# A change to a kernel

A Trainium2 kernel in raw Bass. Each change is traced through the code before it is run; then its result is given, and at the end why.

## The inputs

From the reference program:

~~~python
kernel_name = 'mk_prb_d2_jaxref_r4_67f8dc'
~~~

The reference program's inputs, by name, type and shape:

~~~text
L0_attn_x: float32 [4, 1024, 512]
L0_attn_l_q1: float32 [8]
L0_attn_l_k1: float32 [8]
L0_attn_l_q2: float32 [8]
L0_attn_l_k2: float32 [8]
L0_attn_wq: float32 [1024, 512]
L0_attn_wk: float32 [1024, 512]
L0_attn_wv: float32 [512, 512]
L0_attn_wo: float32 [512, 512]
L0_ffn_W1: float32 [2048, 512]
L0_ffn_W2: float32 [512, 2048]
L0_ffn_W3: float32 [2048, 512]
L1_attn_Wr: float32 [512, 512]
L1_attn_Wf: float32 [512, 512]
L1_attn_Wc: float32 [512, 512]
L1_attn_Wo: float32 [512, 512]
L1_attn_ln_scale: float32 [512]
L1_ffn_router_w: float32 [64, 512]
L1_ffn_w_gate: float32 [64, 512, 192]
L1_ffn_w_up: float32 [64, 512, 192]
L1_ffn_w_down: float32 [64, 192, 512]
~~~

## The kernel

This version passes the check below. Parts that the changes do not touch are left out, as marked.

~~~python
import concourse.bass as bass
from concourse import mybir
from collections import deque
from contextlib import ExitStack
import math
import numpy as np
F32 = mybir.dt.float32
F32R = mybir.dt.float32r
BF16 = mybir.dt.bfloat16
I32 = mybir.dt.int32
ALU = mybir.AluOpType
ACT = mybir.ActivationFunctionType
AX = mybir.AxisListType
P = 128
D = 512
KT = D // P
S = 1024
NT = S // P
# ... lines 19 to 21 left out
E = 64
TOPK = 8
CAP = 128
# ... lines 25 to 29 left out
MASKED = -1e30
ROW = D + E
# ... lines 32 to 35 left out
def hadamard_w2(nc, W2T, had, w2p):
    NC = HID // P
    PIECES = 4
# ... lines 39 to 42 left out
    with ExitStack() as ctx:
        def sb(name, shape, dt=F32):
            return ctx.enter_context(nc.sbuf_tensor(name, shape, dt))
        def sem(name):
            return ctx.enter_context(nc.semaphore(name))
# ... lines 48 to 55 left out
        s_in, s_c, s_h = [sem(f"had_in{i}") for i in range(PIECES)], sem("had_const"), sem("had_hr")
        s_sum, s_dif, s_dif2 = sem("had_sum"), sem("had_dif"), sem("had_dif_pool")
# ... lines 58 to 164 left out
def layer0(nc, x, wqk, wvT, woT, lam, w1T, w3T, w2p, ident_d, mask_d, v_d, split_d, rec_w, ln_scale, gates_d, mv_d, x2, batches):
    STEPS = HEADS * NT
# ... lines 167 to 169 left out
    with ExitStack() as ctx:
        def sb(name, shape, dt=F32):
            return ctx.enter_context(nc.sbuf_tensor(name, shape, dt))
        def pb(name, shape):
            return ctx.enter_context(nc.psum_tensor(name, shape, F32))
        def sem(name):
            return nc.alloc_semaphore(name)
# ... lines 177 to 185 left out
        w1 = sb("w_gate", [P, 2, 2, KT, P], F32R)
        w3 = sb("w_up", [P, 2, 2, KT, P], F32R)
        w2 = sb("w_down", [P, 4, 2, D], F32R)
# ... lines 189 to 197 left out
        Y = sb("layer_sum", [P, NT, D])
        OT = sb("outT", [P, 2 * P])
        ident = sb("ident_sb", [P, P])
        fold = sb("fold", [P, DH])
        identb = sb("identb", [P, P], BF16)
        mask = sb("maskb", [P, P], BF16)
# ... lines 204 to 220 left out
        s_c, s_cast, s_half_set, s_prime, s_fold = (sem("z_" + n) for n in ("const", "cast", "half", "prime", "fold"))
# ... lines 222 to 233 left out
        s_scf, s_max, s_exp = sem("z_sc_filled"), sem("z_max"), sem("z_exp")
# ... lines 235 to 366 left out
        def both(v):
# ... lines 368 to 402 left out
        with nc.Block() as block:
            @block.sync
            def _(sp):
# ... lines 406 to 418 left out
                def load_halves(v):
                    kind, b, a, c = v
                    first = piece[kind, 0, a, c]
                    sem_, count = halves_stored(v)
# ... lines 423 to 511 left out
            def _(dve):
# ... lines 513 to 544 left out
                        ins = dve.scalar_tensor_tensor(Q[:, r, 1, c], gbank("P", b, h, q), 0.125,
                                                       Q[:, r, 0, c].bitcast(F32), ALU.mult, ALU.subtract)
                    else:
                        ins = dve.tensor_tensor(K[:, r, 1, c], gbank("P", b, h, q), K[:, r, 0, c].bitcast(F32), ALU.subtract)
                    ins.then_inc(s_gbfree, 1)
                for b, i, hb, s in phases():
# ... lines 551 to 556 left out
                    if b is not None:
# ... lines 558 to 562 left out
                        if g is not None:
                            h = g // 4
                            dve.wait_ge(s_ox, b * GROUPS + g + 1)
                            if h % 2 == 0:
                                at = (b, 16 * (h // 2) + g % 4 * 2 + 1, 2) if h else (b - 1, STEPS + g % 4 * 2 + 1, 2)
# ... lines 568 to 581 left out
                                dve.scalar_tensor_tensor(hf[:, u % 2, :], sg[:, :], 1.0, gbank("GU", b, i), ALU.add, ALU.mult)\
# ... lines 583 to 586 left out
                                dve.tensor_tensor(hf[:, u % 2, :], hf[:, u % 2, :], gbank("GU", b, i), ALU.mult)\
# ... lines 588 to 710 left out
            def _(act):
# ... lines 712 to 745 left out
                for b, i, hb, s in phases():
# ... lines 747 to 770 left out
                    if b is not None:
# ... lines 772 to 780 left out
                        if pair_at(i):
                            at = (b, i - 1) if i % 16 else (b, i - 9) if i > 16 else (b - 1, STEPS + 7)
# ... lines 783 to 819 left out
            def _(pe):
# ... lines 821 to 840 left out
                def gate_up(b, i):
                    u = i // 2
                    m, half = unit(u)
# ... lines 844 to 893 left out
                def scores(b, i):
# ... lines 895 to 898 left out
                    done = b * STEPS + i - (1 if 1 <= j < 4 else 0)
# ... lines 900 to 913 left out
                for b, i, hb, s in phases():
# ... lines 915 to 964 left out
                            project(b, *proj_at(i))
# ... lines 966 to 976 stand in the diff
    FP = FE // FJ
# ... lines 978 to 980 left out
    with ExitStack() as ctx:
        def sb(name, shape, dt=F32):
            return ctx.enter_context(nc.sbuf_tensor(name, shape, dt))
        def pb(name, shape):
            return ctx.enter_context(nc.psum_tensor(name, shape, F32))
        def sem(name):
            return nc.alloc_semaphore("y_" + name)
        PP = pb("proj_ps", [P, 2, D])
        TT = pb("rows_ps", [P, 2, D])
        XP = pb("xt_ps", [P, D])
# ... lines 991 to 997 stand in the diff
        W_fc = sb("w_fc", [P, 2, 2, 2, KT, P], F32R)
        W_r = sb("w_r", [P, 2, 2, KT, P], F32R)
        xT = [sb("t_xT_hi", [P, KT, S], F32R), sb("t_xT_lo", [P, KT, S], F32R)]
        F = sb("forget", [P, 2, GC, S])
        C = sb("cell", [P, 2, GC, S])
        FU = sb("forget_up", [P, GC, S])
        diff = sb("scan_diff", [P, GC, S // 2])
        R = sb("read_gate", [P, KT, S])
        Z = sb("gated", [P, 2, 2, KT, P], F32R)
# ... lines 1007 to 1013 stand in the diff
        mv = sb("t_mv", [P, batches, NT, 2])
# ... lines 1015 to 1034 stand in the diff
        wgu = sb("e_gate_up", [P, 2, 2, KT * FE])
        wd = sb("e_down", [FP, 2, FJ * D])
        xg = sb("e_rows", [P, XG, ROW])
        eT = sb("e_xT", [P, 2, D])
        sg = sb("e_silu", [P, 2, FE])
        hm = sb("e_hidden", [P, 2, FE])
# ... lines 1041 to 1047 stand in the diff
        s_tst = [[sem(f"xn_stored{p}_{t}") for t in range(NT)] for p in range(2)]
        s_mv_in, s_var, s_root, s_shift, s_xn = (sem(n) for n in ("mv_in", "var", "root", "shift", "xn"))
        s_again = [sem(f"xn_again{t}") for t in range(4)]
# ... lines 1051 to 1059 stand in the diff
        s_sq, s_sqs, s_ms, s_mean, s_msq, s_rroot = (sem(n) for n in ("square", "sq_sum", "ms", "mean", "msq", "rms"))
        s_z, s_zh, s_zl = sem("gated"), sem("gated_high"), sem("gated_low")
# ... lines 1062 to 1066 left out
        def route_ops():
            for b in range(batches):
                for i in range(NT + 1):
# ... lines 1070 to 1087 stand in the diff
        def stream():
            yield ("router",), 0
# ... lines 1090 to 1096 left out
            for o in range(batches + 1):
# ... lines 1098 to 1105 left out
                if o < batches:
                    for w in range(2):
                        for c in range(2):
                            for h in range(2):
# ... lines 1110 to 1117 stand in the diff
                    yield ("sums", o - 1, 1), 0.9
                    yield ("rms", o - 1), 0
                    yield ("zsplit", o - 1, 0), 0
                    yield ("zsplit", o - 1, 1), 0
# ... lines 1122 to 1127 left out
                if o < batches:
# ... lines 1129 to 1140 left out
                    if o == batches - 1:
                        yield ("gap",), 20.0
                        yield ("due", o, 1), 0
        def schedule():
            todo, route = deque(stream()), deque(route_ops())
# ... lines 1146 to 1153 stand in the diff
            while todo or n < E:
                s = len(made)
                e = n if started is not None and s >= started and n < E else None
                items, scan_now, route_now = [], [], []
                if e is not None:
                    n += 1
                left = sum(c for _, c in todo)
                allowed = left / max(1, E - 3 - (n - 1)) if e is not None else 0.0
                dve = 0.9 if e is not None else 0.0
                spent = 0.0
# ... lines 1164 to 1170 stand in the diff
                        forced = v[1:] not in done
                        assert (v[1], v[2]) in done or (v[1], v[2]) in gates_at, v
                        while scans and (v[1], v[2]) not in done:
                            x = scans.popleft()
# ... lines 1175 to 1199 left out
                if gates and (gates[0][0] + gates[0][1] == 0 or previous(gates[0]) in done):
                    gates_at[gates[0]] = s
                    items.append(("gates",) + gates.popleft())
                busy = busy + allowed - spent if e is not None else 0.0
                items += [v for at, v in later if at <= s]
                later = [(at, v) for at, v in later if at > s]
                room = min(room, 1.0) + (min(spent + 6.2 - dve, 5.0) if e is not None else (spent if spent else 3.0) - dve)
                while room > 0:
                    took = False
                    if route:
                        v, cost = route[0]
# ... lines 1211 to 1243 stand in the diff
                        room -= scan_cost(x[2])
                        took = True
                        if x[2] == SCAN_OPS - 1:
                            done[x[0], x[1]] = s
# ... lines 1248 to 1250 left out
                for og in [og for og in done if og in asked and og not in zmul_wait]:
                    zmul_wait[og] = True
# ... lines 1253 to 1258 left out
        for e, items, _, _ in plan:
# ... lines 1260 to 1286 left out
        def level(g, k, odd):
            h = 1 << k
            at = (2 * h if odd else h) - 1
# ... lines 1290 to 1296 left out
        with nc.Block() as block:
            @block.sync
            def _(sp):
# ... lines 1300 to 1305 left out
                def load_fc(o, c):
# ... lines 1307 to 1310 left out
                    sp.dma_start(W_fc[:, c % 2].rearrange("p a b k n -> p (a b k n)").bitcast(F32),
                                 gates_d[c][:, 0:4 * D]).then_inc(s_wfc[c % 2], 16)
                def load_r(o, c):
# ... lines 1314 to 1317 left out
                    sp.dma_start(W_r[:, c % 2].rearrange("p b k n -> p (b k n)").bitcast(F32),
                                 gates_d[c][:, 4 * D:6 * D]).then_inc(s_wr[c % 2], 16)
                def load_again(o, t):
# ... lines 1321 to 1323 left out
                    sp.dma_start(xn[:, t % 4, :], tile_rows(table, TURNS[o], t)[:, 0:D]).then_inc(s_again[t % 4], 16)
# ... lines 1325 to 1329 left out
                def load_down(n):
                    if n >= 2:
                        sp.wait_ge(s_y, n - 1)
                    sp.dma_start(wd[:, n % 2, :], w_down[n].rearrange("(p j) n -> p (j n)", j=FJ)).then_inc(s_wd[n % 2], 16)
                sp.dma_start(mv[:, :, :, :].rearrange("p b t n -> p b (t n)"), mv_d.rearrange("b p n -> p b n")).then_inc(s_mv_in, 16)
                for t in range(NT):
# ... lines 1336 to 1343 stand in the diff
                sp.dma_start(table[T:T + P, :], zero).then_inc(s_pad, 16)
                sp.dma_start(out[T:T + P, :], zero[:, 0:D]).then_inc(s_pad, 16)
                for e, items, _, _ in plan:
# ... lines 1347 to 1351 left out
                    for v in items:
                        if v[0] == "head":
                            b, t = v[1:]
                            sp.wait_ge(s_xn, b * NT + t + 1)
                            sp.dma_start(tile_rows(table, b, t)[:, 0:D], x_tile(b, t)).then_inc(s_tst[b % 2][t], 16)
# ... lines 1357 to 1387 left out
                            load_again(v[1], v[2] + 4)
# ... lines 1389 to 1410 stand in the diff
                                      xT[0][:, :, t * P:(t + 1) * P].bitcast(F32), ALU.subtract).then_inc(s_ttl, 1)
# ... lines 1412 to 1445 left out
                def mean_squares(o):
# ... lines 1447 to 1449 left out
                    dve.tensor_scalar(rms[:, :], MS[:, 0:NT], 1.0 / D, RMS_EPS, ALU.mult, ALU.add).then_inc(s_mean, 1)
# ... lines 1451 to 1455 left out
                def route(v):
                    kind, b = v[0], v[1] if len(v) > 1 else None
                    if kind == "top":
                        i = b * NT + v[2]
                        if v[2] == 0:
                            dve.wait_ge(s_lg, b + 1)
                        if v[2] < NT:
                            dve.max(top[:, i, :], L[:, i, :]).then_inc(s_top, 1)
                        if v[2]:
                            dve.wait_ge(s_top, i)
                            dve.match_replace(rest[:, i - 1, :], top[:, i - 1, :], L[:, i - 1, :], -3.0e38).then_inc(s_rest, 1)
# ... lines 1467 to 1481 stand in the diff
                    if kind == "topsum":
                        dve.wait_ge(s_sum, 2)
                        dve.tensor_reduce(den[:, :], ex[:, :, :], AX.X, ALU.add).then_inc(s_sum, 1)
                    if kind == "den":
                        dve.wait_ge(s_sum, 3)
# ... lines 1487 to 1543 stand in the diff
                        dve.tensor_copy(wt[:, e % 4:e % 4 + 1], xg[:, e % XG, D + e:D + e + 1]).then_inc(s_wt, 1)
                    ahead, cost = 0, 0.0
                    while e is not None and ahead < len(scans) and cost < 1.6:
                        cost += scan_cost(scans[ahead][2])
# ... lines 1548 to 1550 left out
                    if e is not None:
                        dve.wait_ge(s_sg, e + 1)
                        dve.tensor_tensor(hm[:, e % 2, :], sg[:, e % 2, :], GU[:, FE:2 * FE], ALU.mult).then_inc(s_hm, 1)
                    for v in items:
                        if v[0] == "head" and v[1] == batches - 1:
                            low_rows(v, v[2])
                        if v[0] == "keep":
                            b = v[1]
                            dve.wait_ge(s_co, b + 1)
                            dve.tensor_copy(L[:, b * NT:(b + 1) * NT, :], CO[:, :].rearrange("p (t e) -> p t e", e=E)).then_inc(s_lg, 1)
# ... lines 1561 to 1579 left out
            def _(pool):
# ... lines 1581 to 1588 left out
                def gates(o, g):
# ... lines 1590 to 1594 left out
                    for k in range(LV - 1):
# ... lines 1596 to 1599 left out
                        pool.tensor_tensor(FU[:, :, base:base + (S >> (k + 1))], level(g, k, False)[0], level(g, k, True)[0],
                                           ALU.mult).then_inc(s_fl, 1)
# ... lines 1602 to 1607 left out
                def scatter(n):
# ... lines 1609 to 1611 left out
                    pool.indirect_dma_start(out, bass.IndirectOffsetOnAxis(slots[:, n:n + 1], 0), ys[:, n % 3, :], None,
                                            compute_op=ALU.add).then_inc(s_chain, 16)
                for b in range(batches):
                    head_root(b)
                opened = False
# ... lines 1617 to 1623 stand in the diff
                            for t in range(NT):
# ... lines 1625 to 1632 left out
                    for v in items:
                        if v[0] == "router":
                            pool.wait_ge(s_wh, 1)
                            pool.tensor_tensor(rw[:, 1].rearrange("p k n -> p (k n)"), xn[:, 0, :],
# ... lines 1637 to 1643 stand in the diff
                                .then_inc(s_gate, 1)
                        if v[0] == "gates":
                            gates(*v[1:])
                        if v[0] == "square":
                            o, g = v[1:]
                            pool.wait_ge(s_sq, 2 * o + g + 1)
                            pool.tensor_tensor(F[:, g, 0, :], F[:, g, 0, :], F[:, g, 1, :], ALU.add).then_inc(s_sqs, 1)
# ... lines 1651 to 1659 left out
                        if v[0] == "yadd":
# ... lines 1661 to 1664 left out
                            pool.dma_start(tile_rows(out, TURNS[o], 4 * q, 4).rearrange("(t p) n -> p t n", p=P), Y[:, q],
                                           accum_op=ALU.add).then_inc(s_chain, 16)
# ... lines 1667 to 1670 left out
            def _(act):
# ... lines 1672 to 1684 left out
                def item(v):
                    if v[0] == "router":
                        act.wait_ge(s_w, 16)
                        act.activation(rw[:, 0].rearrange("p k n -> p (k n)"), xn[:, 0, :], ACT.Copy).then_inc(s_wh, 1)
# ... lines 1689 to 1696 left out
                    if v[0] == "logit":
# ... lines 1698 to 1701 left out
                        act.activation(Y[0:E, h, 0, :], RT[0:E, :], ACT.Copy).then_inc(s_rows, 1)
# ... lines 1703 to 1708 stand in the diff
                    if v[0] == "turn":
                        high_rows(v, v[2])
                    if v[0] == "proj":
                        _, o, w, c, h = v
                        act.wait_ge(s_ppf, pp[v] + 1)
                        half = slice(h * D, (h + 1) * D)
# ... lines 1715 to 1735 left out
                    if v[0] == "zsplit":
# ... lines 1737 to 1740 left out
                        act.activation(Z[:, t % 2, 0], gated_tile(t), ACT.Copy).then_inc(s_zh, 1)
                    if v[0] == "outp":
                        o, t = v[1:]
# ... lines 1744 to 1750 stand in the diff
                def rows_out(n):
                    act.wait_ge(s_xp, n + 1)
                    act.activation(eT[:, n % 2, :], XP[:, :], ACT.Copy).then_inc(s_eT, 1)
                def y_out(n):
# ... lines 1755 to 1758 left out
                    act.activation(ys[:, n % 3, :], YP[:, :], ACT.Copy, scale=wt[:, n % 4:n % 4 + 1]).then_inc(s_ys, 1)
                act.wait_ge(s_c, 48)
                for e, items, _, _ in plan:
                    if e == 0:
                        rows_out(0)
                    if e is not None:
                        act.wait_ge(s_gu, e + 1)
                        act.activation(sg[:, e % 2, :], GU[:, 0:FE], ACT.Silu).then_inc(s_sg, 1)
# ... lines 1767 to 1778 left out
                y_out(E - 1)
# ... lines 1780 to 1786 stand in the diff
                        pe.wait_ge(*((s_ttl, low[u] + 1) if u in low else (s_tth, tt[u] + 1)))
                    for k in range(KT):
                        ins = pe.transpose(rows_bank(v)[:, k * P:(k + 1) * P], tile[:, k * P:(k + 1) * P], ident[:, :])
# ... lines 1790 to 1797 left out
                def item(v, turned):
# ... lines 1799 to 1802 left out
                    if v[0] == "logit":
# ... lines 1804 to 1806 left out
                        if 2 * b + h:
                            pe.wait_ge(s_rows, 2 * b + h)
# ... lines 1809 to 1820 left out
                    if v[0] == "cols":
                        b = v[1]
                        pe.wait_ge(s_rows, 2 * b + 2)
                        if b:
                            pe.wait_ge(s_lg, b)
# ... lines 1826 to 1843 stand in the diff
                        turn(v, xn[:, t % 4, :])
                    if v[0] == "proj":
# ... lines 1846 to 1850 left out
                        dst = open_bank(v)
# ... lines 1852 to 1866 left out
                    if v[0] == "outp":
# ... lines 1868 to 1871 left out
                        dst = open_bank(v)
# ... lines 1873 to 1911 left out
                for e, items, _, _ in plan:
# ... lines 1913 to 1925 left out
                    means += sum(v[0] == "rms" for v in items)
                    if e is not None:
                        hidden_turn(e, means)
# ... lines 1929 to 1935 stand in the diff
        return nc.dram_tensor(name, shape, F32, kind="Internal").ap()
# ... lines 1937 to 1939 left out
    gates_d = scratch("gates_split", (KT, P, 8 * D))
    mv_d = scratch("ln2_moments", (batches, P, 2 * NT))
    table = scratch("token_table", (T + P, ROW))
    hadamard_w2(nc, W2T, had, w2p)
    with nc.cleanup_on_exit():
# ... lines 1945 to 1951 stand in the diff
    import concourse.bacc as _bacc
    from concourse.bass_utils import run_bass_kernel_spmd as _run
    a = {k: np.asarray(v) for k, v in inputs.items()}
    f32 = np.float32
    x = a["L0_attn_x"]
    B, _, _ = x.shape
    T = B * S
# ... lines 1959 to 1964 left out
    ident = np.eye(P, dtype=f32)
    query, key = np.arange(P)[:, None], np.arange(2 * P)[None]
    mask = np.concatenate([np.where(key > query + P * t, MASKED, 0.0) for t in range(2)], 1).astype(f32)
# ... lines 1968 to 1975 stand in the diff
        "wvT": by_partition(a["L0_attn_wv"].T),
        "woT": by_partition(a["L0_attn_wo"].T),
        "lam": np.broadcast_to(lam, (P,) + lam.shape),
        "w1T": a["L0_ffn_W1"].T,
# ... lines 1980 to 1985 left out
        "ln_scale": a["L1_attn_ln_scale"].reshape(KT, P).T,
        "rwT": by_partition(np.concatenate([rw, rw], 0).T),
# ... lines 1988 to 1994 stand in the diff
    for name, v in arrays.items():
        v = np.ascontiguousarray(v)
        sent[f"in_{name}_dram"] = v
        args[name] = nc.dram_tensor(f"in_{name}_dram", v.shape, mybir.dt.from_np(v.dtype), kind="ExternalInput").ap()
# ... lines 1999 to 2002 left out
~~~

## The check

Each version is built for the chip and then run in the instruction-level simulator with its race detector on. The run must end, and the outputs must be finite and agree with the reference within bounds. A version can fail by a data race, a semaphore race, a deadlock, NaN or inf, wrong values, a read of memory that it has not written, or a refusal by the build. The simulator fills memory that was never written with NaN and refuses most reads of bytes that still belong to an earlier tile. The race detector takes semaphore waits and drains, with what follows from them, as order. Queue order serves between TensorE's matmuls and transposes, except in the row-tile case below; on another engine it does not order a compute instruction's write after an earlier compute instruction's read, whatever the distance. It also counts as data races, when nothing orders them, two engines on one PSUM bank and 32-partition quadrant, reads included; two matmuls from different row tiles of one tiling mode into one bank and quadrant; and two Pool instructions in which different Q7 cores both read or both write the same 16 partitions, the cores being counted from each operand's start partition. A wait on an engine's compute instruction covers its earlier compute instructions. Most reads of SBUF or PSUM bytes last written under another tensor's name are refused, padding included.

## Change 1, to the kernel above

~~~diff
--- before.py
+++ after.py
@@ -966,11 +966,13 @@
                     if hb is not None and s == HEAD_SLOTS - 1:
                         for q in range(4):
                             project(hb, 0, q)
-def tail(nc, rwT, ident_d, rev_d, pcol_d, w_gate, w_up, w_down, gates_d, mv_d, x2, table, out,
+def tail(nc, rwT, ident_d, whole_d, pad_d, w_gate, w_up, w_down, gates_d, mv_d, x2, table, out,
          batches):
     T = batches * S
     NTT = T // P
-    ROUNDS = CAP // 8
+    G = P // NTT
+    NG = E // G
+    BANKS = 3
     LV = int(math.log2(S))
     GC = 2
     FJ = 2
@@ -991,7 +993,9 @@
         GU = pb("gu_ps", [P, D])
         HP = pb("ht_ps", [P, D])
         YP = pb("y_ps", [P, D])
-        RT, CO, MT, VT, MS = YP, XP, GU, XP, HP[:, FJ * P:FJ * P + 2 * NT]
+        RT, CO, MS = YP, XP, HP[:, FJ * P:FJ * P + 2 * NT]
+        found, start = HP[:, 0:2 * E], HP[:, 2 * E:2 * E + NG]
+        free = [GU, YP, XP]
         slots = sb("slots", [P, E], I32)
         ident = sb("t_ident", [P, P])
         W_o = sb("w_o", [P, KT, 2, D], F32R)
@@ -1007,7 +1011,7 @@
         rw = Z[:, 0]
         xn = sb("xn_again", [P, 4, D])
         Y = sb("rec_out", [P, 2, NT // 2, D])
-        rev = Y[:, 0, 3, :]
+        whole_f = Y[:, 0, 3, 0:3 * P + 2 + 2 * G]
         zero = diff[:, :, :].rearrange("p a n -> p (a n)")[:, 0:ROW]
         ones = sb("t_ones", [P, 1])
         neg_half = sb("t_neg_half", [P, NT])
@@ -1015,20 +1019,21 @@
         rstd = sb("t_rstd", [P, batches, NT])
         shift = sb("t_shift", [P, batches, NT])
         rms = sb("t_rms", [P, NT])
-        offset = sb("half_offset", [P, 1])
-        pcol = sb("pcol_sb", [P, 1])
+        pad = sb("pad_rows", [P, 1])
         with ExitStack() as first_use:
             def early(name, shape, dt=F32):
                 return first_use.enter_context(nc.sbuf_tensor(name, shape, dt))
             L = early("all_logits", [P, NTT, E])
             rest = early("without_top", [P, NTT, E])
             ex = early("route_exp", [P, NTT, E])
-            sel = early("selected", [P, NTT, E])
+            sel = early("selected", [P, E, NTT], BF16)
+            past = rest[:, 0:NTT // 2, :].rearrange("p i e -> p (i e)").bitcast(BF16).rearrange("p (g n) -> p g n", n=P)
+            inside = early("slot_in_tile", [P, NG, P], BF16)
+            count = early("running_count", [P, NG, P], BF16)
+            near = early("tokens_ahead", [P, 2, G * P], BF16)
+            whole = early("whole_numbers", [P, 3 * P + 2 + 2 * G], BF16)
+            minus = early("minus_one", [P, P], BF16)
             top = early("top_values", [P, NTT, TOPK])
-            drawn = early("drawn", [P, CAP])
-            both = early("both_halves", [E, 2, 2 * CAP])
-            first = early("first_tokens", [E, CAP])
-            vt = early("slot_keys", [P, E])
             tmp = early("slot_tmp", [P, E])
             zsum = early("z_sum", [P, NTT])
             den = early("top_sum", [P, NTT])
@@ -1041,7 +1046,8 @@
         hT = sb("e_hiddenT", [FP, 2, FJ * P])
         wt = sb("e_weight", [P, 4])
         ys = sb("e_y", [P, 3, D])
-        key = [rest[:, :, :].rearrange("p i e -> p (i e)"), L[:, :, :].rearrange("p i e -> p (i e)")]
+        upto, below, slot_no = whole[:, 0:P], whole[:, P:2 * P], whole[:, 2 * P:3 * P]
+        tile_one, one_none = whole[:, 3 * P:3 * P + 2 * G], whole[:, 3 * P + 2 * G:3 * P + 2 * G + 2]
         s_c, s_set, s_w, s_wh, s_wl, s_wo = (sem(n) for n in ("const", "set", "router_in", "router_high", "router_low", "w_o_in"))
         s_half, s_zero, s_pad = sem("half_set"), sem("zeros"), sem("pad_stored")
         s_xa = [[sem(f"x_in{p}_{t}") for t in range(NT)] for p in range(2)]
@@ -1051,9 +1057,9 @@
         s_ttf, s_tth, s_ttl = sem("rows_turned"), sem("rows_high"), sem("rows_low")
         s_rt, s_rows, s_co, s_lg = sem("logits"), sem("logit_rows"), sem("logit_cols"), sem("logits_kept")
         s_top, s_rest, s_sel, s_sub = sem("top"), sem("rest"), sem("selected"), sem("shifted")
-        s_mt, s_revp, s_key, s_exp, s_sum, s_gate = (sem(n) for n in ("masks", "rev_made", "key", "exp", "sum", "gate"))
-        s_gst, s_drawn, s_left, s_mv, s_first = (sem(n) for n in ("gate_stored", "drawn", "left", "moved", "first"))
-        s_vt, s_slot = sem("slots_turned"), sem("slot")
+        s_whole, s_exp, s_sum, s_gate, s_gst = (sem(n) for n in ("whole_made", "exp", "sum", "gate", "gate_stored"))
+        s_cum, s_count, s_start, s_win = (sem(n) for n in ("cumulated", "counts_kept", "tile_starts", "slot_windows"))
+        s_find, s_near, s_found, s_slot = (sem(n) for n in ("slots_found", "compared", "counted", "slot"))
         s_wfc, s_wr = [sem("w_fc0"), sem("w_fc1")], [sem("w_r0"), sem("w_r1")]
         s_ppf, s_ppe = sem("pp_filled"), sem("pp_out")
         s_aff, s_fl, s_scan = sem("forget_made"), sem("forget_level"), sem("scan")
@@ -1070,18 +1076,14 @@
                     yield ("top", b, i), 0.5
                 yield ("sel", b), 0.8
                 yield ("sub", b), 0.8
-                yield ("key", b), 0.9
-                for r in range(6 * (b - 1), min(6 * b, ROUNDS)) if b else ():
-                    yield ("early", r), 2.6
             yield ("zsum",), 2.4
-            for r in range(ROUNDS):
-                yield ("draw", r), 3.0 if r + 1 < ROUNDS else 1.5
-                if r == 3:
-                    yield ("topsum",), 2.4
-                    yield ("den",), 0.8
-            for r in range(ROUNDS):
-                yield ("merge", r), 1.0
-            yield ("slot",), 1.5
+            for q in range(4):
+                yield ("window", q), 1.6
+            yield ("topsum",), 2.4
+            yield ("den",), 0.8
+            for g in range(NG):
+                yield ("near", g), 0.7
+            yield ("slot",), 0.6
         def scan_cost(j):
             k = j // 3 if j < 3 * LV else LV - 2 - (j - 3 * LV) // 3
             return 0.25 + (S >> k) / 950.0
@@ -1110,8 +1112,8 @@
                                 if o and (w, c, h) == (1, 0, 0):
                                     yield ("due", o - 1, 1), 0
                                 yield ("proj", o, w, c, h), 2.7
-                        if o == 0 and w == 0:
-                            yield ("cols", batches - 1), 0.9
+                                if (o, w, c, h) == (0, 0, 0, 0):
+                                    yield ("cols", batches - 1), 0.9
                 else:
                     yield ("gap",), 10.0
                 if o:
@@ -1146,8 +1148,8 @@
             scans, done, asked = deque(), {}, {}
             made, n, busy, room = [], 0, 0.0, 0.0
             started = None
-            ready = {"keep": -1, "mask_turn": {}, "route": 0}
-            cols_at, turn_at, zmul_wait, gates, gates_at = {}, {}, {}, deque(), {}
+            ready, find_at = {}, {}
+            cols_at, zmul_wait, gates, gates_at = {}, {}, deque(), {}
             def previous(og):
                 return (og[0], 0) if og[1] else (og[0] - 1, 1)
             later = []
@@ -1164,7 +1166,7 @@
                 items += [v for at, v in later if at <= s]
                 later = [(at, v) for at, v in later if at > s]
                 while todo and (e is None or spent + todo[0][1] / 2 <= allowed + busy):
-                    if todo[0][0][0] == "due" and todo[0][0][1:] not in done and route and scans and scans[0][0:2] not in gates_at:
+                    if todo[0][0][0] == "due" and route:
                         break
                     v, cost = todo.popleft()
                     if v[0] == "due":
@@ -1211,33 +1213,38 @@
                         k = v[0]
                         b = v[1] if len(v) > 1 else None
                         ok = {"top": cols_at.get(b, s) < s,
-                              "key": b in turn_at and turn_at.get(b, s) < s,
                               "zsum": ready.get("exp", s) < s,
-                              "merge": b != 0 or ready.get("moved", s) < s,
+                              "window": ready.get("start", s) < s,
+                              "topsum": ready.get("mask", s) < s,
+                              "near": find_at.get(b, s) < s,
                               "slot": ready.get("slot", s) < s}.get(k, True)
                         if ok:
                             route.popleft()
                             route_now.append(v)
                             room -= cost
                             took = True
-                            if k == "sel":
-                                turn_at[b] = s + 1
-                                later.append((s + 1, ("selturn", b)))
+                            if k == "sel" and b == batches - 1:
+                                later += [(s + 1, ("cum", 0)), (s + 1, ("cum", 1)), (s + 2, ("cum", 2)), (s + 2, ("cum", 3)),
+                                          (s + 3, ("starts",))]
+                                ready["start"] = s + 3
                             if k == "sub" and b == batches - 1:
                                 ready["exp"] = s + 1
                                 later.append((s + 1, ("exp",)))
                             if k == "zsum":
+                                ready["mask"] = s + 1
                                 later.append((s + 1, ("mask",)))
+                            if k == "window" and b == 3:
+                                for g in range(NG):
+                                    find_at[g] = s + 1 + g // 2
+                                    later.append((find_at[g], ("find", g)))
                             if k == "den":
                                 later.append((s + 1, ("gatestore",)))
-                            if k == "draw" and b == ROUNDS - 1:
-                                ready["moved"] = s + 1
-                                later.append((s + 1, ("move",)))
-                            if k == "merge" and b == ROUNDS - 1:
+                            if k == "near":
+                                later.append((s + 1, ("counted", b)))
                                 ready["slot"] = s + 1
-                                later.append((s + 1, ("slotturn",)))
                             if k == "slot":
-                                started = s + 2
+                                started = s + 1
+                                later.append((s + 1, ("weights",)))
                     if scans and scans[0][0:2] in gates_at and not took:
                         x = scans.popleft()
                         scan_now.append(x)
@@ -1336,8 +1343,8 @@
                     load_x(0, t)
                 sp.dma_start(ident[:, :], ident_d).then_inc(s_c, 16)
                 sp.dma_start(xn[:, 0, :], rwT.rearrange("p k n -> p (k n)")).then_inc(s_w, 16)
-                sp.dma_start(pcol[:, :], pcol_d).then_inc(s_c, 16)
-                sp.dma_start(rev, rev_d[:, 0:D]).then_inc(s_c, 16)
+                sp.dma_start(pad[:, :], pad_d).then_inc(s_c, 16)
+                sp.dma_start(whole_f, whole_d).then_inc(s_c, 16)
                 for t in range(NT):
                     load_x(1, t)
                 sp.wait_ge(s_zero, 1)
@@ -1389,22 +1396,19 @@
                         if v[0] == "gatestore":
                             sp.wait_ge(s_gate, 1)
                             sp.dma_start(table[0:T, D:ROW].rearrange("(n p) e -> p n e", p=P), ex[:, :, :]).then_inc(s_gst, 16)
-                        if v[0] == "move":
-                            sp.wait_ge(s_drawn, 2 * ROUNDS)
-                            sp.dma_start(both[:, 0, 0:CAP], drawn[0:E, :]).then_inc(s_mv, 16)
-                            sp.dma_start(both[:, 0, CAP:2 * CAP], drawn[E:2 * E, :]).then_inc(s_mv, 16)
-                        if v[0] == "slotturn":
+                        if v == ("counted", NG - 2):
                             sp.wait_ge(s_gst, 16)
                             sp.wait_ge(s_pad, 32)
-                            sp.wait_ge(s_left, 2 * ROUNDS - 1)
+                            sp.wait_ge(s_found, NG - 2)
                             load_gate_up(0)
+                        if v[0] == "weights":
+                            sp.wait_ge(s_slot, 3)
+                            load_down(0)
                             load_gate_up(1)
-                            load_down(0)
             @block.vector
             def _(dve):
                 dve.memset(ones[:, :], 1.0).then_inc(s_set, 1)
-                dve.memset(offset[0:E, :], 0.0).then_inc(s_set, 1)
-                dve.memset(offset[E:P, :], float(T // 2 - P)).then_inc(s_set, 1)
+                dve.memset(minus[:, :], -1.0).then_inc(s_set, 1)
                 def low_rows(v, t):
                     dve.wait_ge(s_tth, tt[v] + 1)
                     dve.tensor_tensor(xT[1][:, :, t * P:(t + 1) * P], rows_bank(v).rearrange("p (k n) -> p k n", k=KT),
@@ -1467,15 +1471,9 @@
                     t = slice(b * NT, (b + 1) * NT) if b is not None and b < batches else None
                     if kind == "sel":
                         dve.wait_ge(s_rest, (b + 1) * NT)
-                        dve.tensor_tensor(sel[:, t, :], rest[:, t, :], L[:, t, :], ALU.not_equal).then_inc(s_sel, 1)
+                        dve.tensor_tensor(sel[:, :, t].rearrange("p e i -> p i e"), rest[:, t, :], L[:, t, :], ALU.not_equal).then_inc(s_sel, 1)
                     if kind == "sub":
                         dve.tensor_tensor(ex[:, t, :], L[:, t, :], spread(top[:, t, 0]), ALU.subtract).then_inc(s_sub, 1)
-                    if kind == "key":
-                        if b == 0:
-                            dve.wait_ge(s_revp, 4)
-                        dve.wait_ge(s_mt, b + 1)
-                        dve.scalar_tensor_tensor(key[0][:, b * D:(b + 1) * D], rev, float(-b * S), MT[:, :],
-                                                 ALU.add, ALU.mult).then_inc(s_key, 1)
                     if kind == "zsum":
                         dve.wait_ge(s_exp, 1)
                         dve.tensor_reduce(zsum[:, :], ex[:, :, :], AX.X, ALU.add).then_inc(s_sum, 1)
@@ -1487,57 +1485,40 @@
                         dve.scalar_tensor_tensor(den[:, :], zsum[:, :], 1e-20, den[:, :], ALU.mult, ALU.add).then_inc(s_sum, 1)
                         dve.wait_ge(s_sum, 4)
                         dve.reciprocal(den[:, :], den[:, :]).then_inc(s_sum, 1)
-                    if kind == "early":
-                        r = b
-                        w, half = drawn[:, 8 * r:8 * r + 8], slice(0, T // 4)
-                        if r == 0:
-                            dve.wait_ge(s_key, batches // 2)
-                        else:
-                            dve.wait_ge(s_left, r)
-                        dve.max(w, key[r % 2][:, half]).then_inc(s_drawn, 1)
-                        dve.wait_ge(s_drawn, r + 1)
-                        if r + 1 < ROUNDS:
-                            dve.match_replace(key[(r + 1) % 2][:, half], w, key[r % 2][:, half], 0.0).then_inc(s_left, 1)
-                        else:
-                            dve.tensor_copy(key[0][:, T // 4 - CAP:T // 4], drawn[:, :]).then_inc(s_left, 1)
-                    if kind == "draw":
-                        r = b
-                        w, rest_ = drawn[:, 8 * r:8 * r + 8], slice(T // 4 - CAP, T // 2)
-                        if r == 0:
-                            dve.wait_ge(s_key, batches)
-                        dve.wait_ge(s_left, ROUNDS + r)
-                        dve.max(w, key[r % 2][:, rest_]).then_inc(s_drawn, 1)
-                        if r + 1 < ROUNDS:
-                            dve.wait_ge(s_drawn, ROUNDS + r + 1)
-                            dve.match_replace(key[(r + 1) % 2][:, rest_], w, key[r % 2][:, rest_], 0.0).then_inc(s_left, 1)
-                    if kind == "merge":
-                        r = b
-                        w = first[:, 8 * r:8 * r + 8]
-                        if r == 0:
-                            dve.wait_ge(s_mv, 32)
-                        else:
-                            dve.wait_ge(s_left, 2 * ROUNDS - 1 + r)
-                        dve.max(w, both[:, r % 2, :]).then_inc(s_first, 1)
-                        if r + 1 < ROUNDS:
-                            dve.wait_ge(s_first, r + 1)
-                            dve.match_replace(both[:, (r + 1) % 2, :], w, both[:, r % 2, :], 0.0).then_inc(s_left, 1)
+                    if kind == "window":
+                        if b == 0:
+                            dve.wait_ge(s_start, 1)
+                            dve.tensor_tensor(past[:, :, :], slot_no.unsqueeze(1).to_broadcast([P, NG, P]),
+                                              start.unsqueeze(2).to_broadcast([P, NG, P]), ALU.subtract).then_inc(s_win, 1)
+                        if b == 1:
+                            dve.wait_ge(s_win, 1)
+                            dve.tensor_tensor(inside[:, :, :], past[:, :, :], count[:, :, P - 1:P].to_broadcast([P, NG, P]),
+                                              ALU.is_lt).then_inc(s_win, 1)
+                        if b == 2:
+                            dve.wait_ge(s_win, 2)
+                            dve.scalar_tensor_tensor(inside[:, :, :], past[:, :, :], 0.0, inside[:, :, :], ALU.is_ge, ALU.mult)\
+                               .then_inc(s_win, 1)
+                        if b == 3:
+                            dve.wait_ge(s_win, 3)
+                            dve.tensor_tensor(past[:, :, :], past[:, :, :], inside[:, :, :], ALU.mult).then_inc(s_win, 1)
+                    if kind == "near":
+                        dve.wait_ge(s_find, b + 1)
+                        if b >= 2:
+                            dve.wait_ge(s_found, b - 1)
+                        dve.tensor_scalar(near[:, b % 2, :], free[b % BANKS][:, :], 0.0, None, ALU.is_le).then_inc(s_near, 1)
                     if kind == "slot":
-                        dve.wait_ge(s_vt, 1)
-                        dve.tensor_copy(vt[:, :], VT[:, 0:E]).then_inc(s_slot, 1)
+                        dve.wait_ge(s_found, NG)
+                        v = found.rearrange("p (e n) -> p n e", n=2)
+                        dve.tensor_copy(tmp[:, :], v[:, 1, :]).then_inc(s_slot, 1)
                         dve.wait_ge(s_slot, 1)
-                        dve.tensor_scalar(tmp[:, :], vt[:, :], 0.0, pcol[:, 0:1], ALU.is_equal, ALU.mult).then_inc(s_slot, 1)
+                        dve.scalar_tensor_tensor(tmp[:, :], v[:, 0, :], pad[:, 0:1], tmp[:, :], ALU.subtract, ALU.mult).then_inc(s_slot, 1)
                         dve.wait_ge(s_slot, 2)
-                        dve.tensor_tensor(tmp[:, :], tmp[:, :], vt[:, :], ALU.subtract).then_inc(s_slot, 1)
-                        dve.wait_ge(s_slot, 3)
-                        dve.tensor_scalar(slots[:, :], tmp[:, :], float(T), None, ALU.add).then_inc(s_slot, 1)
+                        dve.tensor_scalar(slots[:, :], tmp[:, :], pad[:, 0:1], None, ALU.add).then_inc(s_slot, 1)
                 dve.wait_ge(s_mv_in, 16)
                 dve.tensor_scalar(rstd[:, :, :], mv[:, :, :, 1], LN_EPS, None, ALU.add).then_inc(s_var, 1)
                 dve.tensor_scalar(shift[:, :, :], mv[:, :, :, 0], -1.0, None, ALU.mult).then_inc(s_var, 1)
                 dve.wait_ge(s_c, 48)
-                dve.wait_ge(s_set, 3)
-                for i in range(3, -1, -1):
-                    dve.tensor_scalar(rev[:, i * P:(i + 1) * P], rev[:, 0:P], -2.0 * P * i, offset[:, 0:1],
-                                      ALU.add, ALU.add).then_inc(s_revp, 1)
+                dve.tensor_copy(whole[:, :], whole_f).then_inc(s_whole, 1)
                 for e, items, scans, routes in plan:
                     if e is not None:
                         dve.wait_ge(s_xg[e % XG], 16 * (e // XG + 1))
@@ -1617,7 +1598,7 @@
                 for e, items, _, _ in plan:
                     if e is not None and not opened:
                         opened = True
-                        pool.wait_ge(s_slot, 4)
+                        pool.wait_ge(s_slot, 3)
                         pool.wait_ge(s_gst, 16)
                         pool.wait_ge(s_pad, 32)
                         for p in range(2):
@@ -1637,7 +1618,7 @@
                                                rw[:, 0].rearrange("p k n -> p (k n)").bitcast(F32), ALU.subtract).then_inc(s_wl, 1)
                         if v[0] == "mask":
                             pool.wait_ge(s_sum, 1)
-                            pool.tensor_tensor(ex[:, :, :], ex[:, :, :], sel[:, :, :], ALU.mult).then_inc(s_sum, 1)
+                            pool.tensor_tensor(ex[:, :, :], ex[:, :, :], sel[:, :, :].rearrange("p e i -> p i e"), ALU.mult).then_inc(s_sum, 1)
                         if v[0] == "gatestore":
                             pool.wait_ge(s_sum, 5)
                             pool.tensor_tensor(ex[:, :, :], ex[:, :, :], den[:, :].unsqueeze(2).to_broadcast([P, NTT, E]), ALU.mult)\
@@ -1703,6 +1684,11 @@
                         if h == 1 and b + 1 < batches:
                             normalise(b + 1, 0)
                             normalise(b + 1, 1)
+                    if v[0] == "cum":
+                        q = v[1]
+                        act.wait_ge(s_cum, q + 1)
+                        act.activation(count[:, G * q:G * q + G, :].rearrange("p g n -> p (g n)"), free[q % BANKS][:, :], ACT.Copy)\
+                           .then_inc(s_count, 1)
                     if v[0] == "exp":
                         act.wait_ge(s_sub, batches)
                         act.activation(ex[:, :, :], ex[:, :, :], ACT.Exp).then_inc(s_exp, 1)
@@ -1744,7 +1730,7 @@
                         act.wait_ge(s_ppf, pp[v] + 1)
                         act.wait_ge(s_rroot, o + 1)
                         if o == 0 and t == 3:
-                            act.wait_ge(s_key, batches)
+                            act.wait_ge(s_whole, 1)
                         if o and t % 4 == 0:
                             act.wait_ge(s_chain, 16 * (link["yadd", o - 1, t // 4] + 1))
                         act.activation(Y[:, t // 4, t % 4, :], bank(v), ACT.Copy, scale=rms[:, t:t + 1]).then_inc(s_ppe, 1)
@@ -1780,7 +1766,8 @@
             @block.tensor
             def _(pe):
                 pe.wait_ge(s_c, 48)
-                pe.wait_ge(s_set, 3)
+                pe.wait_ge(s_set, 2)
+                pe.wait_ge(s_whole, 1)
                 def turn(v, tile):
                     if tt[v] >= 2:
                         u = by_turn[tt[v] - 2]
@@ -1826,18 +1813,43 @@
                         for t in range(NT):
                             ins = pe.transpose(CO[:, t * E:(t + 1) * E], Y[0:E, t // 4, 0, t % 4 * P:(t % 4 + 1) * P], ident[0:E, 0:E])
                         ins.then_inc(s_co, 1)
-                    if v[0] == "selturn":
-                        b = v[1]
-                        pe.wait_ge(s_sel, b + 1)
-                        if b:
-                            pe.wait_ge(s_key, b)
-                        for i in range(NT // 2):
-                            pair = sel[:, b * NT + 2 * i:b * NT + 2 * i + 2, :].rearrange("p h e -> p (h e)")
-                            ins = pe.transpose(MT[:, i * P:(i + 1) * P], pair, ident[:, :])
-                        ins.then_inc(s_mt, 1)
-                    if v[0] == "slotturn":
-                        pe.wait_ge(s_first, ROUNDS)
-                        pe.transpose(VT[:, 0:E], first[:, :], ident[0:E, 0:E]).then_inc(s_vt, 1)
+                    if v[0] == "cum":
+                        q = v[1]
+                        pe.wait_ge(s_sel, batches)
+                        if q == 0:
+                            pe.wait_ge(s_rows, 2 * batches)
+                            pe.wait_ge(s_lg, batches)
+                        if q >= BANKS:
+                            pe.wait_ge(s_count, q - BANKS + 1)
+                        for j in range(G):
+                            g = G * q + j
+                            ins = pe.matmul(free[q % BANKS][:, j * P:(j + 1) * P], sel[:, G * g:G * g + G, :].rearrange("p e i -> p (e i)"),
+                                            upto, start=True, stop=True)
+                        ins.then_inc(s_cum, 1)
+                    if v[0] == "starts":
+                        pe.wait_ge(s_count, NG // G)
+                        pe.matmul(start, below, count[:, :, P - 1], start=True, stop=True).then_inc(s_start, 1)
+                    if v[0] == "find":
+                        g = v[1]
+                        pe.wait_ge(s_win, 4)
+                        if g >= BANKS:
+                            pe.wait_ge(s_near, g - BANKS + 1)
+                        j, rows = g % G, slice(g % G * NTT, (g % G + 1) * NTT)
+                        for i in range(G):
+                            at, dst = g // G * G + i, free[g % BANKS][:, i * P:(i + 1) * P]
+                            pe.matmul(dst, count[rows, at, :], inside[rows, at, :], start=True, stop=False)
+                            ins = pe.matmul(dst, minus[rows, :], past[rows, at, :], start=False, stop=True)
+                        ins.then_inc(s_find, 1)
+                    if v[0] == "counted":
+                        g = v[1]
+                        pe.wait_ge(s_near, g + 1)
+                        if g == 0:
+                            for at in range(NG):
+                                pe.matmul(found[:, 2 * G * at:2 * G * (at + 1)], inside[:, at, :], tile_one, start=True, stop=False)
+                        for i in range(G):
+                            e = G * (g // G * G + i) + g % G
+                            ins = pe.matmul(found[:, 2 * e:2 * e + 2], near[:, g % 2, i * P:(i + 1) * P], one_none, start=False, stop=True)
+                        ins.then_inc(s_found, 1)
                     if v[0] == "turn":
                         o, t = v[1:]
                         pe.wait_ge(s_again[t % 4], 16 * ((o - 1) * 2 + t // 4 + 1))
@@ -1929,7 +1941,7 @@
                         turned = e + 1
                 down(E - 1)
 def transformer(nc, x, wqk, wvT, woT, lam, w1T, w3T, W2T, wr, wf, wc, wo, ln_scale, rwT, w_gate, w_up, w_down,
-                ident, mask, had, rev, pcol, out):
+                ident, mask, had, whole, pad, out):
     T = x.shape[0]
     batches = T // S
     def scratch(name, shape):
@@ -1945,7 +1957,7 @@
         layer0(nc, x, wqk, wvT, woT, lam, w1T, w3T, w2p, ident, mask, v_d, split_d, (wf, wc, wr, wo), ln_scale,
                gates_d, mv_d, out, batches)
     with nc.cleanup_on_exit():
-        tail(nc, rwT, ident, rev, pcol, w_gate, w_up, w_down, gates_d, mv_d, out, table, out, batches)
+        tail(nc, rwT, ident, whole, pad, w_gate, w_up, w_down, gates_d, mv_d, out, table, out, batches)
 def by_partition(w):
     return np.ascontiguousarray(w.reshape(-1, P, w.shape[1]).transpose(1, 0, 2))
 def kernel(**inputs):
@@ -1968,8 +1980,14 @@
     had = np.ones((1, 1), f32)
     while had.shape[0] < P:
         had = np.block([[had, had], [had, -had]])
-    rev = np.concatenate([np.tile(T - h * (T // 2) - np.arange(T // 2), (E, 1)) for h in range(2)], 0).astype(f32)
-    pcol = np.arange(P, dtype=f32)[:, None]
+    tiles = T // P
+    n = np.arange(P)
+    own = np.repeat(n[:, None] // tiles == np.arange(P // tiles)[None], 2, 1)
+    tile_one = own * np.where(np.arange(own.shape[1])[None] % 2, 1, P * (n % tiles)[:, None])
+    whole = np.concatenate([n[:, None] <= n[None],
+                            (n[:, None] // tiles == n[None] // tiles) & (n[:, None] < n[None]),
+                            np.tile(n, (P, 1)), tile_one, np.ones((P, 1)), np.zeros((P, 1))], 1).astype(f32)
+    pad = (T + n).astype(f32)[:, None]
     arrays = {
         "x": x.reshape(T, D),
         "wqk": wqk,
@@ -1988,7 +2006,7 @@
         "w_gate": a["L1_ffn_w_gate"],
         "w_up": a["L1_ffn_w_up"],
         "w_down": a["L1_ffn_w_down"],
-        "ident": ident, "mask": mask, "had": had, "rev": rev, "pcol": pcol,
+        "ident": ident, "mask": mask, "had": had, "whole": whole, "pad": pad,
     }
     nc = _bacc.Bacc("TRN2", target_bir_lowering=False, num_devices=1)
     sent, args = {}, {}
~~~

### Trace

1. The diff, in order.
- Header: `ROUNDS` goes; `G = P // NTT`, `NG = E // G` and `BANKS` come.
- PSUM: `found` = HP columns 0:128 and `start` = HP 128:144, in the bank where `MS` holds 256:272; `free = [GU, YP, XP]`.
- SBUF: `whole_f` lies in `Y[:, 0, 3]`; `pad` is new; `sel` becomes BF16 [P, E, NTT]; `past` is a BF16 view of `rest`; `inside`, `count`, `near`, `whole` and `minus` are new; the key and draw buffers go.
- Semaphores: `s_whole`, `s_cum`, `s_count`, `s_start`, `s_win`, `s_find`, `s_near`, `s_found` are new; `s_slot` ends at 3.
- Plan: window/near route ops, cum/starts/find/counted items, `due` held while `route` is non-empty, and last `cols` moved.
- SP: constant loads, early `load_gate_up(0)`, and a `weights` item.
- DVE: constants, sel, window, near, slot. Pool: `s_slot` 3, mask through a view. ACT: count copies, `s_whole` wait. PE: cum, starts, find, counted.
- Host: `whole` and `pad`.

2. Sizes. The removed `key` writes D columns per batch into NTT·E = 2048, and `range(6 * (b - 1), min(6 * b, ROUNDS))` reaches 16 at b = 3, so batches = 4. Then T = 4096, NTT = 32, G = 4, NG = 16. `whole_f` has 384 + 2 + 8 = 394 columns, and the host array has 3·128 + 8 + 2 = 394. `past` needs 16·128 BF16 = 4096 bytes, which is 16·64 F32 of `rest`. All match.

3. Constants. SP posts three 16s on `s_c`, giving 48. DVE waits 48, copies `whole`, and raises `s_whole`. PE waits `s_set` 2 and `s_whole` 1. ACT's first write of `Y[:, 0, 3]` at `o == 0 and t == 3` waits `s_whole` 1. Logit rows use `Y[0:E, h, 0, :]`, another slice. `upto`, `below`, `slot_no` and `tile_one` hold 0..127 and 128·31 = 3968, exact in BF16.

4. cum. q = 0 waits `s_sel` 4, `s_rows` 8 and `s_lg` 4, so RT (YP) and CO (XP) are drained. q = 3 returns to GU after `s_count` 1. Output rows are (expert, tile) pairs, columns are tokens, values at most 128: exact in BF16. ACT reads each bank after `s_cum` q+1.

5. Windows. Could `past` overwrite `rest` under its readers? `window 0` waits `s_start`, behind `s_count`, `s_cum` and `s_sel` 4, which covers the sel reads on DVE. Each later window waits `s_win`. The BF16 rounding of `slot_no - start` touches only magnitudes above 256, outside 0 ≤ past < count. Exact where used.

6. find. Row tile is g%4, bank g%3. find 0 uses row tile 0 into GU; find 3 uses row tile 3 into GU. Do two row tiles meet there? find 3 waits `s_near` 1, and near 0 waited `s_find` 1, so find 0 is complete. find 15 waits `s_near` 13, covering find 12 in the same bank. Inside each find, `start=True` is followed at once by its `start=False` on the same columns, so the later clear by the next i harms nothing finished. The value is count − past, with tokens as rows and slots as columns. near 2 waits `s_found` 1 before reusing slot 0; closed.

7. Early weight load. `wgu` follows the closed `first_use` scope. With FE = 192, one slot is 6 KiB, inside the 8 KiB of `L`; slot 1 covers the end of `L` and the first 4 KiB of `rest`. `load_gate_up(0)` waits `s_found` 14, which lies behind every sel and sub read of `L`. `load_gate_up(1)` waits `s_slot` 3, behind all finds reading `past`. `load_down(0)` comes after the same `s_slot` wait and after `s_gst`, so `ex` is stored. Pool gathers also wait `s_slot` 3. These overlays are ordered.

8. HP bank. Might an `MS` matmul clear bits mid-way through the count? `if todo[0][0][0] == "due" and route: break` holds `sums` until the route list is empty, and `slot` leaves it only after the last `counted`. Pool's first expert work also waits `s_slot` 3 before its squares. No outside matmul comes between.

9. Does the count's own opening keep its bits? At g = 0:
`for at in range(NG): pe.matmul(found[:, 2 * G * at:2 * G * (at + 1)], inside[:, at, :], tile_one, start=True, stop=False)`.
Trip at = 0 writes columns 0:8, clearing the bank's bits and setting those of 0:8. Trip at = 1 writes 8:16 with `start=True`. The Trainium skill's PSUM page states that a first-flag matmul clears the written bits of the entire 2 KiB bank in the quadrants it writes, leaving the data. The output has 128 partitions, so all four quadrants of HP lose the bits of 0:8. Trip 7 likewise clears 48:56. After trip 15 only columns 120:128 have bits set.

10. Following additions: `pe.matmul(found[:, 2 * e:2 * e + 2], near[...], one_none, start=False, stop=True)`. For g = 0, i = 0, e = 0: columns 0:2 have clear bits, so the matmul overwrites instead of adding. `one_none` is [1, 0], hence column 0 becomes only the near count and column 1 becomes 0; the tile base 128·tile and the presence flag are lost. Middle case g = 7, i = 0: at = 4, e = 19, columns 38:40, clear bits, the same result. Last case g = 15, i = 3: at = 15, e = 63, columns 126:128, bits set, correct sum. Each expert's pair is touched once in this phase, so no later write restores it.

11. slot. DVE copies `v[:, 1, :]` to `tmp`: 0 for experts 0..59. The next op gives (v0 − pad)·0 = 0, and adding `pad` yields T + n for every slot. Those experts gather the zero pad rows `table[T:T + P]` and scatter into `out[T:T + P]`. No index is out of bounds and no value is NaN: `found` was fully written. Only experts 60..63 see their tokens, so nearly all of the expert contribution is absent from the output.

12. Remaining places. Mask on Pool reads `sel` through a permuted view in SBUF, legal, behind `s_sum` 1. `scalar_tensor_tensor` in slot takes one PSUM tensor and one SBUF tensor, within VectorE's limit. `topsum` waits `s_sum` 2 and pool's `gatestore` waits 5; their counts are unchanged. Removed waits on `s_key`, `s_mt` and `s_vt` go with their producers.

13. Weighing. Orderings, shapes and overlays close on the printed waits. The repeated `start=True` on one bank with groups left open is certain on every schedule and, by the PSUM page, raises no error on the chip and gives finite wrong slot indices there. Expected: the run ends and the comparison fails.

Verdict before the run: it gives wrong values (chance of passing: 6 in 100).

### Result

The version deadlocked.

~~~text
DeadlockException: Deadlock detected!
simulate(): machine quiescent with 41 timeline(s) still parked — deadlock:
  core 0 I-30856: parked on SemWait { wait: SyncWait { sync_type: semaphore, id: 195, ant_name: Some("y_pp_filled"), wait_mode: sem_ge_imm, wait_value: Some(12), wait_reg: None }, receive_overhead_ns: 0 }
  core 0 I-31459: parked on SemWait { wait: SyncWait { sync_type: semaphore, id: 189, ant_name: Some("y_counted"), wait_mode: sem_ge_imm, wait_value: Some(1), wait_reg: None }, receive_overhead_ns: 7 }
  core 0 I-33071: parked on SemWait { wait: SyncWait { sync_type: semaphore, id: 190, ant_name: Some("y_slot"), wait_mode: sem_ge_imm, wait_value: Some(3), wait_reg: None }, receive_overhead_ns: 8 }
  core 0 I-34168: parked on SemWait { wait: SyncWait { sync_type: semaphore, id: 195, ant_name: Some("y_pp_filled"), wait_mode: sem_ge_imm, wait_value: Some(12), wait_reg: None }, receive_overhead_ns: 4 }
  core 0 I-35693: parked on SemWait { wait: SyncWait { sync_type: semaphore, id: 188, ant_name: Some("y_compared"), wait_mode: sem_ge_imm, wait_value: Some(3), wait_reg: None }, receive_overhead_ns: 29 }
[cut]
~~~

## Trying a fix

In the part shown (the message is cut), one wait is `y_compared` at 3 and one is `y_counted` at 1. The second is DVE's `near` 2, waiting `s_found` 1. The first fits PE's `find` 5, by `g - BANKS + 1`. `find_at[g] = s + 1 + g // 2` queues finds 4 and 5 for slot s+3. `near` 0 is allowed at s+2 at the earliest, so `counted` 0 comes at s+3 or later, behind `find` 5. The ring is closed: `find` 5, `near` 2, `counted` 0. Waits for `y_slot` 3 and `y_pp_filled` 12 follow from it. A repair must plan each find behind the comparison and count that free its buffers; the planner is the place, since the waits protect real reuse. The written-bit fault of steps 9 and 10 also stands, so only the first opening may clear HP.

~~~diff
--- before.py
+++ after.py
@@ -1235,6 +1235,6 @@
                                 later.append((s + 1, ("mask",)))
                             if k == "window" and b == 3:
-                                for g in range(NG):
-                                    find_at[g] = s + 1 + g // 2
+                                for g in range(2):
+                                    find_at[g] = s + 1
                                     later.append((find_at[g], ("find", g)))
                             if k == "den":
@@ -1242,4 +1242,7 @@
                             if k == "near":
                                 later.append((s + 1, ("counted", b)))
+                                if b + 2 < NG:
+                                    find_at[b + 2] = s + 1
+                                    later.append((s + 1, ("find", b + 2)))
                                 ready["slot"] = s + 1
                             if k == "slot":
@@ -1846,5 +1849,5 @@
                         if g == 0:
                             for at in range(NG):
-                                pe.matmul(found[:, 2 * G * at:2 * G * (at + 1)], inside[:, at, :], tile_one, start=True, stop=False)
+                                pe.matmul(found[:, 2 * G * at:2 * G * (at + 1)], inside[:, at, :], tile_one, start=at == 0, stop=False)
                         for i in range(G):
                             e = G * (g // G * G + i) + g % G
~~~

`find` b+2 now follows `counted` b in the plan, and `near` b+2 is only allowed a slot later, so its `s_found` wait points to an earlier slot. In HP the first opening clears all bits; the other fifteen overwrite clear columns and set them, so the later counts add. The remaining risk is a race or an ordering that rests on left-out lines, since the longer route shifts the slots; the printed waits look closed. Chance of passing: 77 in 100.

The patched version stopped with an error in the simulator.

~~~text
RuntimeError: I-35680: start=False matmul into ht_ps outside an open accumulation group in that PSUM bank (none started, already stopped, or the data belongs to another group): missing start=True?
~~~

### A second try, on top of the first

The run gives no deadlock message this time: the planned ring did not stop it, and the written-bit repair fell short. The message names a `start=False` matmul into `ht_ps`, which is HP, with no open group in the bank. In `counted` 0 the first of `NG` openings now opens the group. The additions follow, and every one carries `stop=True`. The first, e = 0, stops the group; the next, i = 1, e = 4, columns 8:10, comes with `start=False` after that stop, the message's "already stopped". All 64 additions have this flag. That the refused I-35680 is this second addition is likely; its operands are not shown. One opening over the bank needs one stop, on the last addition, g = `NG - 1`, i = `G - 1`. A new `start=True` would clear the bits again. The pairs in `find` already open and stop in turn, and stay.

~~~diff
--- before.py
+++ after.py
@@ -1852,5 +1852,6 @@
                         for i in range(G):
                             e = G * (g // G * G + i) + g % G
-                            ins = pe.matmul(found[:, 2 * e:2 * e + 2], near[:, g % 2, i * P:(i + 1) * P], one_none, start=False, stop=True)
+                            ins = pe.matmul(found[:, 2 * e:2 * e + 2], near[:, g % 2, i * P:(i + 1) * P], one_none, start=False,
+                                            stop=g == NG - 1 and i == G - 1)
                         ins.then_inc(s_found, 1)
                     if v[0] == "turn":
~~~

HP now holds one group from the first opening to the last of the 64 additions, and DVE reads `found` only after `s_found` 16, when it is stopped. The `due` hold keeps the `sums` matmuls out of the bank meanwhile. If the simulator ties groups to columns instead of the bank, it could still refuse a later opening or a read; a late race or another plan slot is the other risk. Chance of passing: 75 in 100.

The patched version passed the check.

The run confirms the pair: the planned ring is gone and HP is opened and stopped once. Neither was tested alone; the flag values of steps 9 and 10 were never run, nor was the patched version on a chip. The single `stop` satisfies the simulator's group rule; by the PSUM page `last_mm` acts as 0x0. So the first try's written-bit repair did not fall short for the chip, and the second try changes nothing there: it only meets the simulator's rule. Two finds are in flight instead of `BANKS`, 3, more order than the banks need. No printed line shows another place to mend.

## Why change 1 failed

The deciding rule comes from the code: each queue stops at its wait, so an item that feeds another engine must stand ahead of an item that waits on that engine for work that depends on that feed. The hang guide likewise names unsatisfiable waits as a cause, so a chip would hang too.

Before the change the plan kept this order. A `selturn` was filed only when its own `sel` was taken, and the `key` of the batch before stood earlier in the route, so its `s_key` wait looked back.

The second fault is in the flags of the count. By the Trainium skill's PSUM page, the first matmul of an accumulation group carries the first flag, the middle ones neither flag, and the last one the last flag. In this kernel the simulator refuses a `start=False` matmul once the group in its bank and quadrants has been stopped. The openings of `found` stand unfinished together in one bank, so only the first may carry the first flag; the simulator then takes them and the additions as one group, with one stop at its end.

The trace in hindsight. Step 6 went wrong. It wrote "near 2 waits `s_found` 1 before reusing slot 0; closed", taking the wait only as protection of the `near` buffer. It assumed that `counted` 0 could always run, and never placed it in PE's queue beside the finds filed by `find_at[g] = s + 1 + g // 2`.

Step 13's "Orderings ... close on the printed waits" and "the run ends" are false for the same reason.

Steps 9 to 11 name a second fault that the PSUM page supports: repeated `start=True` clears the bank's bits. The deadlock came first, so its values were not run. Step 10 quotes the additions with `stop=True` and weighs only their start flag; with a single opening, the simulator refused a `start=False` matmul, most likely the one after the first of these stops. On the chip that flag has no effect, so the values that step 10 gives do not depend on it.

To carry over. When a generated plan sets the order of one engine's items, write out that queue for the first trips of a buffer rotation. Check that each item feeding another engine's wait stands ahead of any item that waits on that engine for work behind that wait. Where several sums in one PSUM bank and quadrant are unfinished together, let only the first matmul there carry `start=True`, and for the simulator put the stop after the last addition. Sums that are finished one after another, as in `find`, may each start and stop.
